# A change to a kernel

A Trainium2 kernel in raw Bass. Each change is traced through the code before it is run; then its result is given, and at the end why.

## The inputs

From the reference program:

~~~python
kernel_name = 'mk_flamingo_gated_d1_seqx_r2_a8a510'
~~~

The reference program's inputs, by name, type and shape:

~~~text
x: float32 [2, 2048, 512]
ctx_1024: float32 [2, 154, 512]
g_xattn: float32 [1]
g_ffn: float32 [1]
L0_ffn_gate_w: float32 [8, 512]
L0_ffn_expert_w: float32 [8, 512, 512]
~~~

## The kernel

This version passes the check below. Parts that the changes do not touch are left out, as marked.

~~~python
from contextlib import ExitStack
import concourse.bass as bass
from concourse import mybir
ALU = mybir.AluOpType
ACT = mybir.ActivationFunctionType
F32 = mybir.dt.float32
BF16 = mybir.dt.bfloat16
F16 = mybir.dt.float16
U32 = mybir.dt.uint32
I32 = mybir.dt.int32
AX = mybir.AxisListType
P = 128
BIG = 1e30
EPS = 1e-5
def flamingo_block(nc, x_d, ctx_d, gx_d, gf_d, gate_d, exp_d, out_d):
    B, T, C = x_d.shape
    S = ctx_d.shape[1]
    E = gate_d.shape[0]
    CH = C // P
    NT = B * T // P
    GT = 4
    NG = NT // GT
    GW = GT * P
    GB = NG // B
    ORDER = [b * GB + g for g in (0, GB - 1, 1, GB - 2) for b in range(B)]
    SM = P
# ... lines 27 to 35 stand in the diff
    W1 = W + 1
    TW = W1 + 5
    WORD = TW // 2 - 1
# ... lines 39 to 46 stand in the diff
    NC = -(-NS // CS)
# ... lines 48 to 53 left out
    SR3 = 96
    K = 2
    TB = NT // B
    KT = K * TB
    JT = KT + E - 1
    assert B == 2 and T >= P
    NX = GT
    UX = 4
    UY = 8
    UP = 2
    AHEAD = 11
    SEQ = [(0, j) for j in range(AHEAD)]
# ... lines 66 to 70 left out
    IDS, PARTS = 1, 3
    SETS = IDS + PARTS + 1
    LAST = E + 1
    G = E + 1
    x2_d = [nc.dram_tensor(f"x2_rows{b}", (T, C), F32, kind="Internal").ap() for b in range(B)]
    dist_d = nc.dram_tensor("dist_rows", (ROWS, T), F32, kind="Internal").ap()
    stop_d = nc.dram_tensor("stops", (P, NS), F32, kind="Internal").ap()
    with ExitStack() as ctx:
        def sb(name, shape, dt=F32):
            return ctx.enter_context(nc.sbuf_tensor(name, shape, dt))
        def sem(name):
            return ctx.enter_context(nc.semaphore(name))
        psum = ctx.enter_context(nc.psum_tensor("psum", [P, 8, 512], F32))
        x = sb("tokens", [P, NT, C])
        big = sb("big", [P, CH, B * T])
# ... lines 86 to 94 stand in the diff
        half = NT * C // 2
# ... lines 96 to 122 left out
        turnm, turnr = early[:, 0:HP], early[:, HP:2 * HP]
# ... lines 124 to 127 left out
        (cls, size, per, base, leave, inner, edge, outer, blk, sign, offs, offj, starts, inlane, jv, jcol) = (
            lv[:, k:k + 1] for k in range(16))
        last = sb("last_rows", [P, NB])
        flips = sb("flips", [P, P // 2])
        aab = sb("aab", [P, B])
# ... lines 133 to 136 left out
        cgx = sb("ctx_gate", [P, B, G])
# ... lines 138 to 144 stand in the diff
        side = sb("side", [P, B])
# ... lines 146 to 149 left out
        bigtile = prow[32:32 + PAD, :].bitcast(F32)[:, 0:T]
        ident = sb("ident", [P, P])
# ... lines 152 to 163 stand in the diff
        eps = sb("eps", [P, 1])
        gates = sb("gates", [P, 2])
# ... lines 166 to 179 stand in the diff
        stopr = work[:, 0:2, :].rearrange("p k c -> p (k c)")[:, 0:2 * (P + 160)].rearrange("p (k r) -> p k r", k=2)
        dsq, dst = work[:, 0:2, :], work[:, 2:4, :]
        gwT = sb("gwT", [P, CH, G])
        sc = sb("sc", [P, 4, NT])
        ssq, sd2 = bb, auxs
# ... lines 185 to 191 stand in the diff
            .rearrange("p (t e) -> p t e", e=E) for k in range(2))
        order = rf[:, NT * E + TB * G + 2 * TB * E:NT * E + TB * G + 3 * TB * E].rearrange("p (e t) -> p e t", e=E)
        tops = rf[:, NT * E + TB * G + 3 * TB * E:NT * E + TB * G + 3 * TB * E + 3 * TB].rearrange(
# ... lines 195 to 215 left out
        sl = NT * E + TB * G + 3 * TB * E + 3 * TB
# ... lines 217 to 229 left out
        earlier = sb("earlier", [P, P], BF16)
        onesq = sb("onesq", [P, P], BF16)
# ... lines 232 to 256 left out
        s_x = [sem(f"x_in{g}") for g in range(NG)]
        s_ctx = sem("ctx_in")
        s_ctr = sem("ctx_rest_in")
        s_gates = sem("gates_in")
        s_pad = sem("pads_out")
        s_const = sem("consts")
        s_pc = sem("pool_chain")
        s_vc = sem("dve_chain")
# ... lines 265 to 285 stand in the diff
        s_do = [sem(f"dist_out{i}") for i in range(2)]
# ... lines 287 to 293 left out
        s_code = sem("codes_laid")
# ... lines 295 to 301 left out
        s_w = [sem(f"expert_in{i}") for i in range(2)]
# ... lines 303 to 306 left out
        s_gc = sem("gate_centred")
        s_gt2 = sem("gate_turned")
        s_gwc = sem("gateT_copied")
        s_cg = sem("ctx_gate_summed")
# ... lines 311 to 319 stand in the diff
        s_fill = sem("entries_filled")
# ... lines 321 to 363 left out
        exp_v = exp_d.rearrange("e (k p) c -> e p k c", p=P)
        def seg(b, h):
            return PAD + (2 * b + h) * SEG
        def skewed(b, h, s0, n):
            row = seg(b, h) - (NB - 1) + s0
            at = dist_d[row:row + n, (NB - 1) * W:NB * W]
            return bass.AP(at.tensor, at.offset, [[T - W, NB], [T, n], [1, W]])
        def tile_of(t):
            return x[:, bass.ds(t, 1), :].rearrange("p o c -> p (o c)")
        def column_of(a, t, j):
# ... lines 374 to 381 stand in the diff
        SQUARED = [[], [], [16, 17], [18, 19], [20, 21, 22], [23, 24, 25], [26, 27], [28, 29, 30], [31]]
# ... lines 383 to 386 left out
        def bank(t):
# ... lines 388 to 393 stand in the diff
            for k in range(2 * B + 1):
                sp.dma_start(dist_d[k * SEG:k * SEG + PAD, :], bigtile[:, :]).then_inc(s_pad, 16)
            def distances_out(u):
                b, h, g = UNITS[u]
                at = (GB - 1 - g if h else g) * GW
                sp.wait_ge(s_dd, u + 1)
# ... lines 400 to 406 stand in the diff
                    sp.wait_ge(s_row, (k - DR + 1) * CS)
                for h in range(2):
                    for b in range(B):
# ... lines 410 to 428 stand in the diff
                sp.dma_start(x[:, GT * g:GT * g + GT, :], x_v[g]).then_inc(s_x[g], 16)
            sp.wait_ge(s_stop, 2)
            sp.dma_start(stop_d[:, :], stops[:, :]).then_inc(s_so, 16)
            sp.wait_ge(s_so, 16)
            for h in range(2):
                for b in range(B):
                    q = (2 * h + b) * NB
                    at = stop_d[q:q + 1, 0 if h else NB - 1:NS]
# ... lines 437 to 454 left out
            for g in range(GB, NG):
                sp.wait_ge(s_x1, GT * (g + 1))
                sp.dma_start(out_v[g], x[:, GT * g:GT * g + GT, :]).then_inc(s_out[g], 16)
        @block.gpsimd
# ... lines 459 to 464 stand in the diff
            nc.gpsimd.memset(zeros[:, :], 0.0).then_inc(s_const, 1)
            nc.gpsimd.memset(onesq[:, :], 1.0).then_inc(s_pc, 1)
            nc.gpsimd.iota(lanei[:, 0:1], [[0, 1]], base=0, channel_multiplier=1).then_inc(s_const, 1)
# ... lines 468 to 484 left out
            for b in range(B):
                cols = flips[:, b * NB:(b + 1) * NB]
                nc.gpsimd.affine_select(out=cols, in_=cols, compare_op=ALU.not_equal, fill=1.0,
                                        base=1 - P // 2 - (b + 1) * NB, pattern=[[1, NB]],
                                        channel_multiplier=1).then_inc(s_const, 1)
            for q in range(2 * B):
                if q:
                    pool.wait_ge(s_pc, 6 + q)
                nc.gpsimd.affine_select(out=last[:, :], in_=last[:, :], compare_op=ALU.not_equal, fill=1.0,
                                        base=1 - (q + 1) * NB, pattern=[[1, NB]], channel_multiplier=1).then_inc(
# ... lines 495 to 509 stand in the diff
                           allow_small_or_imprecise_dtypes=True).then_inc(s_late, 1)
# ... lines 511 to 522 stand in the diff
                n += 1
                pool.wait_ge(s_ctxv, n)
                for p0, p1 in (((0, SR3),), ((32, 64), (64, SR3)), ((64, SR3),))[k]:
                    nc.gpsimd.tensor_copy(srs[p0:p1, :, 0:C], ar[p0:p1, :, :]).then_inc(s_ctxv, 1)
                    n += 1
                    pool.wait_ge(s_ctxv, n)
                if k < 2:
# ... lines 530 to 532 left out
                    nc.gpsimd.tensor_tensor(ar[p0:SR3, :, :], ar[p0:SR3, :, :], srs[p0:SR3, :, 0:C],
                                            ALU.subtract).then_inc(s_ctxv, 1)
                    n += 2
                    pool.wait_ge(s_ctxv, n)
# ... lines 537 to 542 stand in the diff
            nc.gpsimd.tensor_copy(itab[:, :, TW - 1], along(base)).then_inc(s_tabk, 1)
# ... lines 544 to 548 left out
            pool.wait_ge(s_cgc, 3)
            nc.gpsimd.iota(tilen[:, :, :], [[1, JT], [0, KT]], base=0, channel_multiplier=0,
                           allow_small_or_imprecise_dtypes=True).then_inc(s_late, 1)
            nc.gpsimd.iota(keep[:, :], [[0, E], [1, KT]], base=0, channel_multiplier=0,
# ... lines 553 to 559 stand in the diff
                n += 1
                pool.wait_ge(s_cgp, n)
                for p0, p1 in (((0, SR3),), ((32, 64), (64, SR3)), ((64, SR3),))[k]:
                    nc.gpsimd.tensor_copy(srs[p0:p1, :, C:C + G], cgr[p0:p1, :, :]).then_inc(s_cgp, 1)
# ... lines 564 to 621 left out
        def _(v):
            chain = [0]
            def link(ins):
                chain[0] += 1
                ins.then_inc(s_vc, 1)
# ... lines 627 to 633 stand in the diff
            for k in range(3):
# ... lines 635 to 646 left out
                link(v.memset(outer[q * NB:q * NB + 1, :], BIG))
# ... lines 648 to 691 stand in the diff
# ... lines 692 to 709 left out
# ... lines 710 to 717 stand in the diff
# ... lines 718 to 747 left out
            def spread(ap, dims):
                return bass.AP(ap.tensor, ap.offset, [ap.ap[0]] + dims)
# ... lines 750 to 808 left out
            link(v.tensor_scalar(y, owns, per, CODE, ALU.mult, ALU.subtract))
            v.tensor_scalar(ok, y, 0.0, None, ALU.is_gt)
            link(v.tensor_scalar(z, y, sign, offs, ALU.mult, ALU.add))
# ... lines 812 to 820 stand in the diff
            v.tensor_copy(stopr[hl, 1, H - 1:H], jcol[hl, :])
            v.tensor_copy(stopr[hi, 1, H + 1:S], stopr[hi, 0, H:S - 1])
            link(v.tensor_copy(stopr[hi, 1, H:H + 1], jcol[hi, :]))
            for k in range(2):
                ins = v.tensor_copy(stopr[:, k, 160:160 + SR3].rearrange("p (j r) -> p j r", j=3)[:, :, 0:SR],
# ... lines 826 to 834 left out
            def cells(b, half, between=lambda: None):
# ... lines 836 to 844 left out
# ... lines 845 to 851 stand in the diff
            def lnk(ins):
                ln[0] += 1
                ins.then_inc(s_gt, 1)
# ... lines 855 to 861 left out
            def scales(b):
                ts = slice(b * TB, (b + 1) * TB)
                v.wait_ge(s_sd2, b + 1)
                lnk(v.reciprocal(rs2[:, ts], sd2[:, ts]))
                v.tensor_tensor(sc[:, 0, ts], sc[:, 0, ts], rs2[:, ts], ALU.mult).then_inc(s_dif, 1)
# ... lines 867 to 873 stand in the diff
                lnk(v.tensor_tensor(logit[:, :, :], ug[:, :, 0:E], xgs[:, ts, :], ALU.add))
                v.scalar_tensor_tensor(nm2[:, ts], ug[:, :, E], -1.0, mv[:, ts, 0], ALU.mult,
                                       ALU.subtract).then_inc(s_m2, 1)
# ... lines 877 to 1023 left out
# ... lines 1024 to 1030 stand in the diff
                              ctx_d[:, SM:S, :].rearrange("b p c -> p b c")).then_inc(s_ctr, 16)
            act.dma_start(gates[:, 0:1], bass.AP(gx_d.tensor, gx_d.offset, [[0, P], [1, 1]])).then_inc(s_gates, 16)
            act.dma_start(gates[:, 1:2], bass.AP(gf_d.tensor, gf_d.offset, [[0, P], [1, 1]])).then_inc(s_gates, 16)
            def roots(i):
                g = ORDER[i]
                act.wait_ge(s_stat, GT * (i + 1))
                if i == 0:
                    act.wait_ge(s_eps, 1)
                nc.scalar.activation(std[:, GT * g:GT * g + GT], mv[:, GT * g:GT * g + GT, 1], ACT.Sqrt,
                                     bias=eps[:, 0:1]).then_inc(s_std, 1)
            def context_turned(n):
# ... lines 1042 to 1065 stand in the diff
                                     accum_out=gmean[:, :]).then_inc(s_gc, 1)
                act.wait_ge(s_gc, 1)
# ... lines 1068 to 1085 stand in the diff
                if h:
# ... lines 1087 to 1139 stand in the diff
                got = psum[0:G, 3, 0:B * S]
                nc.scalar.mul(cgT[:, :, 0:SM], got.rearrange("p (b r) -> p b r", b=B)[:, :, 0:SM],
                              tgates[0:G, 0:1]).then_inc(s_cgc, 1)
                for b in range(B):
                    rest = psum[0:G, 3, b * S + SM:b * S + SM + 1]
                    nc.scalar.mul(cgT[:, b, SM:SM + SR3].rearrange("p (k r) -> p k r", k=3)[:, :, 0:SR],
                                  bass.AP(rest.tensor, rest.offset, [rest.ap[0], [0, 3], [1, SR]]),
                                  tgates[0:G, 0:1]).then_inc(s_cgc, 1)
# ... lines 1148 to 1155 stand in the diff
            def table(c):
# ... lines 1157 to 1161 left out
            def keep_last(s):
# ... lines 1163 to 1165 left out
                    act.wait_ge(s_mm, 2 * (m - MR + 1))
# ... lines 1167 to 1173 stand in the diff
                table(c)
# ... lines 1175 to 1243 left out
            for n in range(NSEQ):
# ... lines 1245 to 1258 left out
                if n == len(SQUARED) - 1:
# ... lines 1260 to 1349 stand in the diff
                    pe.wait_ge(s_w[e % 2], 16 * (e // 2 + 1))
                if n >= 2:
                    pe.wait_ge(s_wc, n - 1)
                for k in range(GT):
                    ins = nc.tensor.transpose(psum[:, n % 2, k * P:(k + 1) * P],
# ... lines 1355 to 1368 left out
            def keep_last(s):
# ... lines 1370 to 1373 left out
                nc.tensor.matmul(psum[0:P // 2, 7, 0:W], flips[:, :], mrow[:, m % MR, :],
# ... lines 1375 to 1382 stand in the diff
                            rows = aT[:, b, c, 0:H] if h == 0 else aT[:, b, c, H:S][:, ::-1]
                            ins = nc.tensor.matmul(psum[0:G, 3, b * S + h * H:b * S + (h + 1) * H], gwT[:, c, :], rows,
                                                   start=(c == 0), stop=(c == CH - 1))
                ins.then_inc(s_cg, 1)
            def ctx_gate_turn():
                pe.wait_ge(s_cgc, 3)
                for b in range(B):
                    nc.tensor.transpose(psum[:, 3, 320 + b * G:320 + (b + 1) * G], cgT[:, b, 0:SM], ident[0:G, 0:G])
# ... lines 1391 to 1402 stand in the diff
                    keep_last(s)
# ... lines 1404 to 1408 left out
# ... lines 1409 to 1417 stand in the diff
                                ident[0:P // 2, 0:P // 2]).then_inc(s_bestp, 1)
# ... lines 1419 to 1421 left out
            for a, at in enumerate((0, 160)):
                for k in range(2):
                    lo = (2 * a + k) * B
                    ins = nc.tensor.matmul(psum[:, 4, lo:lo + B], stopr[:, k, at:at + P], side[:, :],
                                           start=True, stop=True)
            ins.then_inc(s_end, 1)
# ... lines 1428 to 1434 stand in the diff
                    pe.wait_ge(s_p, 2 * (t // (TB // 2) + 1))
# ... lines 1436 to 1438 left out
                to = (t % TB) * 3 * G
# ... lines 1440 to 1544 left out
_OUTS = [((2, 2048, 512), 'float32')]
# ... lines 1546 to 1561 left out
    got = tuple(r.results[0][f"out_{i}_dram"] for i in range(len(_OUTS)))
    return got[0]
~~~

## The check

Each version is built for the chip and then run in the instruction-level simulator with its race detector on. The run must end, and the outputs must be finite and agree with the reference within bounds. A version can fail by a data race, a semaphore race, a deadlock, NaN or inf, wrong values, a read of memory that it has not written, or a refusal by the build. The simulator fills memory that was never written with NaN and refuses most reads of bytes that still belong to an earlier tile.

## Change 1, to the kernel above

~~~diff
--- before.py
+++ after.py
@@ -27,9 +27,7 @@
     SR = S - SM
     H = S // 2
     assert S == 2 * H and GB == 4
-    UNITS = [(b, g // 2, g) for g in (0, 3, 1, 2) for b in range(B)]
-    UNITS += [(b, h, g) for h, g in ((0, 2), (1, 1)) for b in range(B)]
-    UNITS += [(b, h, g) for h, g in ((0, 3), (1, 0)) for b in range(B)]
+    UNITS = [(i % B, h, ORDER[i] % GB) for i in range(NG) for h in range(2)]
     NU = len(UNITS)
     NB = 32
     W = T // NB
@@ -39,8 +37,7 @@
     NS = H + NB - 1
     PAD = NB
     HP = 80
-    GP = 96
-    HG = GP + E
+    SG = S + E
     SEG = HP + PAD
     ROWS = 2 * B * SEG + PAD
     CS = 8
@@ -86,9 +83,6 @@
         xT = big
         expT = big[:, :, :].rearrange("p c n -> p (c n)").rearrange("p (e c d) -> p e c d", e=E, c=CH)
         prow = sb("prow", [P, 2 * B * T], BF16)
-        BK = 3 * B * GT
-        bbT = prow[0:BK, 0:NG // 2 * P].rearrange("p (j n) -> p j n", n=P)
-        pick = prow[0:BK, NG // 2 * P:NG // 2 * P + B * GT * HP].rearrange("p (k m) -> p k m", m=HP)
         pmain = prow[:, 0:B * T].rearrange("p (b t) -> p b t", b=B)
         prest = prow[:, B * T:2 * B * T].rearrange("p (b t) -> p b t", b=B)
         flat = x[:, :, :].rearrange("p t c -> p (t c)")
@@ -138,7 +132,6 @@
         cgr = sb("ctx_gate_rest", [SR3, B, G])
         gmean = sb("gate_means", [P, 1])[64:64 + E, :]
         stops = flat[:, half + (2 * NS + 1) * TW // 2:half + (2 * NS + 1) * TW // 2 + NS]
-        xg = prow[GP:HG, :].bitcast(F32)
         gw = prow[64:64 + E, :].bitcast(F32)[:, 0:C]
         cgT = flat[0:G, dlo + DR * CS * W1:dlo + DR * CS * W1 + B * (SM + SR3)].rearrange("p (b r) -> p b r", b=B)
         assert B * (SM + SR3) <= C and dlo + DR * CS * W1 + C <= half and (2 * NS + 1) * TW // 2 + NS <= half
@@ -152,12 +145,13 @@
         ones = sb("ones", [1, P])
         am = sb("am", [P, B, C])
         ar = sb("ar", [P, B, C])
-        SA = H + HG
-        aTf = sb("aT", [P, max(B * CH * SA, C + JT * KT // 2 + K * TB * E)])
-        aT = aTf[:, 0:B * CH * SA].rearrange("p (b c n) -> p b c n", b=B, c=CH)
+        aTf = sb("aT", [P, max(B * CH * SG, C + JT * KT // 2 + K * TB * E)])
+        aT = aTf[:, 0:B * CH * SG].rearrange("p (b c n) -> p b c n", b=B, c=CH)
         junk = aTf[:, 0:C]
-        aam = sb("aam", [P, B])
-        aar = sb("aar", [SR, B])
+        cst = sb("ctx_stats", [P, 2, B, 6])
+        cmv = sb("ctx_moments", [P, 2, B, 2])
+        aa = sb("ctx_norms", [P, 2, B])
+        aam, aar = aa[:, 0, :], aa[0:SR, 1, :]
         auxs = sb("aux", [P, NT])
         sm = sb("sm", [P, B, 3, C + G], BF16)
         srs = sb("srs", [SR3, B, C + G], BF16)
@@ -166,14 +160,15 @@
         tgates = sb("tgates", [P, 2])
         stagef = sb("stage", [P, 2 * GT * C])
         stage = stagef[:, :].rearrange("p (h k c) -> p h k c", h=2, k=GT)
+        ctxc = stage[:, 0, :, :]
+        sq = stagef[:, GT * C:GT * C + 2 * GT * SG].rearrange("p (r k n) -> p r k n", r=2, k=GT)
         x2 = stagef[:, :].rearrange("p (n c) -> p n c", c=C)
         st6 = sb("st6", [P, NT, 6])
         mv = sb("mv", [P, NT, 2])
         std = sb("std", [P, NT])
         rstd = sb("rstd", [P, NT])
         bb = sb("bb", [P, NT])
-        bb3 = sb("bb_pieces", [P, NG // 2, BK])
-        bbp = sb("bb_piece", [P, 3, B, GT], BF16)
+        xgs = sb("x_gate", [P, NT, E])
         work = sb("work", [P, 4, GW])
         tmpq = work[:, 2, 0:3 * NS].rearrange("p (k s) -> p k s", k=3)
         held = work[:, 2:4, :].rearrange("p k c -> p (k c)").bitcast(F16).rearrange("p (k c) -> p k c", k=2)
@@ -185,7 +180,6 @@
         rs2 = sb("rs2", [P, NT])
         nm2 = sb("nm2", [P, NT])
         af, rf = (a[:, :, :].rearrange("p b c -> p (b c)") for a in (am, ar))
-        xgs = rf[:, 0:NT * E].rearrange("p (t e) -> p t e", e=E)
         ug = rf[:, NT * E:NT * E + TB * G].rearrange("p (t e) -> p t e", e=G)
         logit, seen = (
             rf[:, NT * E + TB * G + k * TB * E:NT * E + TB * G + (k + 1) * TB * E]
@@ -265,21 +259,20 @@
         s_ac = sem("act_chain")
         s_zero = sem("rest_rows_zeroed")
         s_ctxv = sem("ctx_parts")
+        s_ident = sem("identity_set")
+        s_cc = sem("ctx_centred")
+        s_aam = sem("ctx_norms")
         s_aab = sem("ctx_norms_turned")
-        s_aTz = sem("ctxT_tail_zeroed")
         s_eps = sem("eps_set")
         s_edge = sem("wave_border_set")
         s_aTp = sem("ctx_transposed")
         s_aT = sem("ctxT_copied")
         s_stat = sem("stats")
         s_std = sem("std")
-        s_xn = sem("xn")
-        s_bb = sem("bb")
         s_tr = sem("tr")
         s_tra = sem("tr_copied")
-        s_bbp = sem("bb_rows")
-        s_bbr = sem("bb_rows_copied")
-        s_pick = sem("bb_pick_set")
+        s_d1 = sem("products_by_token")
+        s_ev = sem("squares_by_token")
         s_d2 = sem("d2")
         s_dq = sem("dq")
         s_dd = sem("dd")
@@ -311,9 +304,7 @@
         s_cgw = sem("ctx_gate_weights")
         s_cgc = sem("ctx_gate_copied")
         s_cgp = sem("ctx_gate_pieces")
-        s_xgr = sem("x_gate_rows")
-        s_xg = sem("x_gate_turned")
-        s_xgs = sem("x_gate_scaled")
+        s_xgs = sem("x_gate_kept")
         s_lfill = sem("lane_numbers_laid")
         s_word = sem("word")
         s_next = sem("neighbour_word")
@@ -374,8 +365,10 @@
             return a[:, bass.ds(t, 1), j:j + 1].rearrange("p o c -> p (o c)")
         left = [min(q + 1, NB - 1) for q in range(NB)]
         right = [max(q - 1, 0) for q in range(NB)]
-        CONSTS = 17
-        TR = (0, 1, 5, 6)
+        CONSTS = 16
+        AHEADS = 4
+        TR = (0, 1, 2, 3)
+        AT = (4, 5, 6, 7)
         CG_AT = 0
         RING = (4, 5, 0, 1, 2, 3)
         AR = len(RING)
@@ -388,6 +381,7 @@
             return RING[t % AR] if t < TB else LATE[t - TB]
         @block.sync
         def _(sp):
+            sp.dma_start(am[:, :, :], ctx_d[:, 0:SM, :].rearrange("b p c -> p b c")).then_inc(s_ctx, 16)
             for g in ORDER:
                 sp.dma_start(x[:, GT * g:GT * g + GT, :], x_v[g]).then_inc(s_x[g], 16)
             sp.wait_ge(s_const, CONSTS)
@@ -400,7 +394,7 @@
                 sp.dma_start(dist_d[seg(b, h):seg(b, h) + HP, at:at + GW], dst[0:HP, u % 2, :]).then_inc(s_do[u % 2], 16)
             def chunk(k):
                 n = min(CS, NS - k * CS)
-                units = min(NU, 4 * (k + 1))
+                units = NU // 2 if k == 0 else NU
                 for i in range(2):
                     sp.wait_ge(s_do[i], 16 * (units // 2))
                 if k >= DR:
@@ -410,19 +404,15 @@
                         q = (2 * h + b) * NB
                         sp.dma_start(dring[q:q + NB, k % DR, 0:n, 1:W1], skewed(b, h, k * CS, n)).then_inc(
                             s_dr[k % DR], 16)
-            for u in range(7):
+            for u in range(NU // 2):
                 distances_out(u)
             sp.wait_ge(s_pad, 16 * (2 * B + 1))
-            sp.wait_ge(s_xn, GT * 7)
+            sp.wait_ge(s_tr, CH * (NG - 1))
+            sp.wait_ge(s_stat, GT * (NG - 1))
             chunk(0)
-            distances_out(7)
-            chunk(1)
-            for u in range(8, 12):
+            for u in range(NU // 2, NU):
                 distances_out(u)
-            chunk(2)
-            for u in range(12, NU):
-                distances_out(u)
-            for k in range(3, NC):
+            for k in range(1, NC):
                 chunk(k)
             sp.wait_ge(s_fill, len(FILLS))
             for g in range(GB):
@@ -459,6 +449,9 @@
         def _(pool):
             nc.gpsimd.memset(ar[0:SR3, :, :], 0.0).then_inc(s_zero, 1)
             nc.gpsimd.memset(ident[:, :], 0.0).then_inc(s_pc, 1)
+            pool.wait_ge(s_pc, 1)
+            nc.gpsimd.affine_select(out=ident[:, :], in_=ident[:, :], compare_op=ALU.not_equal, fill=1.0, base=0,
+                                    pattern=[[-1, P]], channel_multiplier=1).then_inc(s_ident, 1)
             for a in (turnm, turnr, flips, last):
                 nc.gpsimd.memset(a[:, :], 0.0).then_inc(s_pc, 1)
             nc.gpsimd.memset(ones[:, :], 1.0).then_inc(s_const, 1)
@@ -495,15 +488,6 @@
                     s_pc if q < 2 * B - 1 else s_const, 1)
             nc.gpsimd.affine_select(out=earlier[:, :], in_=onesq[:, :], compare_op=ALU.is_gt, fill=0.0, base=0,
                                     pattern=[[1, P]], channel_multiplier=-1).then_inc(s_const, 1)
-            nc.gpsimd.affine_select(out=ident[:, :], in_=ident[:, :], compare_op=ALU.not_equal, fill=1.0, base=0,
-                                    pattern=[[-1, P]], channel_multiplier=1).then_inc(s_const, 1)
-            one = onesq[0:BK, 0:1]
-            nc.gpsimd.affine_select(out=pick, in_=bass.AP(one.tensor, one.offset, [one.ap[0], [0, B * GT], [0, HP]]),
-                                    compare_op=ALU.is_ge, fill=0.0, base=0, pattern=[[-3, B * GT], [0, HP]],
-                                    channel_multiplier=1).then_inc(s_pick, 1)
-            pool.wait_ge(s_pick, 1)
-            nc.gpsimd.affine_select(out=pick, in_=pick, compare_op=ALU.is_ge, fill=0.0, base=2,
-                                    pattern=[[3, B * GT], [0, HP]], channel_multiplier=-1).then_inc(s_pick, 1)
             nc.gpsimd.iota(ticks[:, :], [[1, HT]], base=0, channel_multiplier=0,
                            allow_small_or_imprecise_dtypes=True).then_inc(s_late, 1)
             nc.gpsimd.iota(numbers[:, :, :], [[0, K], [P, TB]], base=0, channel_multiplier=1,
@@ -511,12 +495,8 @@
             nc.gpsimd.iota(down[:, :], [[-1, E]], base=E, channel_multiplier=0,
                            allow_small_or_imprecise_dtypes=True).then_inc(s_late, 1)
             nc.gpsimd.memset(gwT[:, :, E], 1.0 / C).then_inc(s_late, 1)
-            pool.wait_ge(s_tr, CH * NG)
-            pool.wait_ge(s_xn, NT)
-            pool.wait_ge(s_ctx, 16)
-            pool.wait_ge(s_ctr, 48)
-            pool.wait_ge(s_ac, 2 * B)
-            pool.wait_ge(s_aT, 2 * B)
+            pool.wait_ge(s_cc, 2)
+            pool.wait_ge(s_aam, 1)
             n = 0
             for k in range(3):
                 nc.gpsimd.tensor_copy(sm[:, :, k, 0:C], am[:, :, :]).then_inc(s_ctxv, 1)
@@ -537,6 +517,8 @@
             def along(a):
                 return bass.AP(a.tensor, a.offset, [a.ap[0], [0, NS]])
             pool.wait_ge(s_lane, 1)
+            pool.wait_ge(s_tr, CH * NG)
+            pool.wait_ge(s_stat, NT)
             nc.gpsimd.memset(itab[:, :, 0], 0.0).then_inc(s_tabk, 1)
             nc.gpsimd.tensor_copy(itab[:, :, 1], along(leave)).then_inc(s_tabk, 1)
             nc.gpsimd.memset(itab[:, :, W + 2:TW - 1], 0.0).then_inc(s_tabk, 1)
@@ -553,7 +535,7 @@
                            allow_small_or_imprecise_dtypes=True).then_inc(s_late, 1)
             pool.wait_ge(s_late, 6)
             nc.gpsimd.tensor_scalar(keep[:, :], keep[:, :], 1.0, None, ALU.min).then_inc(s_late, 1)
-            pool.wait_ge(s_cgc, 5)
+            pool.wait_ge(s_cgc, 7)
             n = 0
             for k in range(3):
                 nc.gpsimd.tensor_copy(sm[:, :, k, C:C + G], cgx[:, :, :]).then_inc(s_cgp, 1)
@@ -627,7 +609,6 @@
                 v.wait_ge(s_vc, chain[0])
             v.memset(eps[:, :], EPS).then_inc(s_eps, 1)
             v.memset(bigtile[:, :], BIG).then_inc(s_const, 1)
-            v.memset(aT[:, :, :, S:SA], 0.0).then_inc(s_aTz, 1)
             link(v.memset(edge, BIG))
             for q in range(2 * B):
                 link(v.memset(edge[q * NB:q * NB + NB - 1, :], 0.0))
@@ -648,44 +629,70 @@
             for q in range(2 * B):
                 b = q % B
                 v.memset(side[q * NB:(q + 1) * NB, b:b + 1], 1.0)
-            def stats(i, ks):
+            def ctx_centred(r):
+                a = am if r == 0 else ar[0:SR3, :, :]
+                n = P if r == 0 else SR3
+                if r == 0:
+                    v.wait_ge(s_ctx, 16)
+                else:
+                    v.wait_ge(s_ctr, 48)
+                for b in range(B):
+                    ins = v.bn_stats(cst[0:n, r, b, :], a[:, b, :])
+                link(ins)
+                for b in range(B):
+                    ins = v.bn_aggr(cmv[0:n, r, b, :], cst[0:n, r, b, :])
+                link(ins)
+                for b in range(B):
+                    ins = v.tensor_scalar(ctxc[0:n, 2 * r + b, :], a[:, b, :], cmv[0:n, r, b, 0:1], None, ALU.subtract)
+                ins.then_inc(s_cc, 1)
+            def ctx_norms():
+                link(v.tensor_tensor(aa[:, :, :], cmv[:, :, :, 0], cmv[:, :, :, 0], ALU.mult))
+                link(v.tensor_tensor(aa[:, :, :], aa[:, :, :], cmv[:, :, :, 1], ALU.add))
+                v.tensor_scalar(aa[:, :, :], aa[:, :, :], float(C), None, ALU.mult).then_inc(s_aam, 1)
+            def stats(i):
                 g = ORDER[i]
+                sl = slice(GT * g, GT * g + GT)
                 v.wait_ge(s_x[g], 16)
-                for k in ks:
+                for k in range(GT):
                     ins = v.bn_stats(st6[:, GT * g + k, :], x[:, GT * g + k, :])
-                if ks[-1] == GT - 1:
-                    link(ins)
-                    for k in range(GT):
-                        v.bn_aggr(mv[:, GT * g + k, :], st6[:, GT * g + k, :]).then_inc(s_stat, 1)
-            def norm(i):
+                link(ins)
+                for k in range(GT):
+                    ins = v.bn_aggr(mv[:, GT * g + k, :], st6[:, GT * g + k, :])
+                    ins.then_inc(s_stat, 1)
+                v.wait_ge(s_stat, GT * (i + 1))
+                link(v.tensor_scalar(bb[:, sl], mv[:, sl, 1], EPS, None, ALU.add))
+                link(v.reciprocal(bb[:, sl], bb[:, sl]))
+                link(v.tensor_scalar(bb[:, sl], bb[:, sl], -float(C) * EPS, float(C), ALU.mult, ALU.add))
+            def squares_by_token(i):
                 g = ORDER[i]
                 sl = slice(GT * g, GT * g + GT)
                 v.wait_ge(s_std, i + 1)
                 link(v.reciprocal(rstd[:, sl], std[:, sl]))
                 if i >= 2:
-                    v.wait_ge(s_tr, CH * (i - 1))
+                    v.wait_ge(s_d2, 2 * (i - 1))
                 for k in range(GT):
                     t = GT * g + k
-                    v.tensor_scalar(stage[:, i % 2, k, :], x[:, t, :], mv[:, t, 0:1], rstd[:, t:t + 1],
-                                    ALU.subtract, ALU.mult).then_inc(s_xn, 1)
-            def by_batch(a):
-                return a.rearrange("p (b t) -> p b t", b=B)
-            def squared_norms(j):
-                ts = slice(GT * ORDER[2 * j], GT * ORDER[2 * j] + GT)
-                var = mv[:, :, :].rearrange("p (b t) k -> p b t k", b=B)[:, :, ts, 1]
-                rs, aux, bbs = by_batch(rstd[:, :])[:, :, ts], by_batch(auxs[:, :])[:, :, ts], by_batch(bb[:, :])[:, :, ts]
-                link(v.tensor_tensor(aux, var, rs, ALU.mult))
-                link(v.scalar_tensor_tensor(bbs, aux, float(C), rs, ALU.mult, ALU.mult))
-                for k in range(3):
-                    link(v.tensor_copy(bbp[:, k, :, :], bbs))
-                    if k < 2:
-                        link(v.tensor_tensor(bbs, bbs, bbp[:, k, :, :], ALU.subtract))
-                v.tensor_copy(bb3[:, j, :].rearrange("p (b t k) -> p k b t", k=3, b=B), bbp[:, :, :, :]).then_inc(s_bb, 1)
-            for i in range(NG):
-                stats(i, range(GT))
-                norm(i)
-                if i % 2:
-                    squared_norms(i // 2)
+                    got = psum[:, 4 + k // 2, k % 2 * SG:(k % 2 + 1) * SG]
+                    if k % 2 == 0:
+                        v.wait_ge(s_d1, GT * i + k + 2)
+                    v.tensor_scalar(sq[:, i % 2, k, :], got, rstd[:, t:t + 1], bb[:, t:t + 1],
+                                    ALU.mult, ALU.add).then_inc(s_ev, 1)
+                    if k % 2:
+                        v.tensor_copy(xgs[:, t - 1:t + 1, :],
+                                      psum[:, 4 + k // 2, 0:2 * SG].rearrange("p (k n) -> p k n", n=SG)[:, :, S:SG]).then_inc(
+                            s_xgs, 1)
+            v.memset(cmv[:, :, :, :], 0.0).then_inc(s_vc, 1)
+            chain[0] += 1
+            v.wait_ge(s_vc, chain[0])
+            ctx_centred(0)
+            ctx_centred(1)
+            ctx_norms()
+            for i in range(3):
+                stats(i)
+            for i in range(AHEADS):
+                squares_by_token(i)
+                if i + 3 < NG:
+                    stats(i + 3)
             v.wait_ge(s_const, CONSTS)
             v.tensor_copy(columns[:, :], counting[:, 1:W1])
             link(v.tensor_scalar(third[:, :], thirds[:, :], 0.0, None, ALU.is_ge))
@@ -710,8 +717,12 @@
             for k, f in enumerate((1.0, -0.5, -4.0 * W)):
                 ins = v.tensor_scalar(eye[:, k, :], ident[:, :], f, None, ALU.mult)
             ins.then_inc(s_lane, 1)
+            for i in range(AHEADS, NG):
+                squares_by_token(i)
+                if i + 3 < NG:
+                    stats(i + 3)
             dedge = flat[:, dlo:dlo + DR * CS * W1].rearrange("p (n w) -> p n w", w=W1)[:, :, 0]
-            v.wait_ge(s_xn, NT)
+            v.wait_ge(s_tr, CH * NG)
             link(v.memset(dedge, 0.0))
             link(v.tensor_scalar(dedge, dedge, edge, None, ALU.add))
             for s in range(NS):
@@ -812,9 +823,6 @@
             link(v.scalar_tensor_tensor(ok, y, float(W1), ok, ALU.is_le, ALU.mult))
             v.tensor_tensor(stops[0:P // 2, :], z[0:P // 2, :], ok[0:P // 2, :], ALU.mult).then_inc(s_stop, 1)
             v.tensor_tensor(stops[P // 2:P, :][:, ::-1], z[P // 2:P, :], ok[P // 2:P, :], ALU.mult).then_inc(s_stop, 1)
-            v.wait_ge(s_xg, 1)
-            v.tensor_tensor(xgs[:, :, :], psum[:, 2, 0:NT * E].rearrange("p (t e) -> p t e", e=E),
-                            spread(std[:, 0:1], [[1, NT], [0, E]]), ALU.mult).then_inc(s_xgs, 1)
             hi = slice(P // 2, P)
             v.wait_ge(s_si, 16 * 2 * B)
             v.tensor_copy(stopr[hl, 1, 0:H - 1], stopr[hl, 0, 1:H])
@@ -845,7 +853,7 @@
                 for k, rows in enumerate((pmain, prest)):
                     v.wait_ge(s_held, n + k + 1)
                     v.tensor_tensor(rows[:, b, cols], held[:, k, :], ticks[:, :], ALU.is_equal).then_inc(s_p, 1)
-            v.wait_ge(s_ac, 2 * B + 1)
+            v.wait_ge(s_ac, 1)
             cells(0, 0)
             cells(0, 1)
             ln = [0]
@@ -867,7 +875,7 @@
             def choose(b, between=lambda: None):
                 ts = slice(b * TB, (b + 1) * TB)
                 v.wait_ge(s_u, TB * (b + 1))
-                v.wait_ge(s_xgs, 1)
+                v.wait_ge(s_xgs, 2 * NG)
                 v.tensor_reduce(ug[:, :, :], psum[:, 6, 0:TB * 3 * G].rearrange("p (t j e) -> p t e j", j=3, e=G),
                                 AX.X, ALU.add).then_inc(s_ur, 1)
                 v.wait_ge(s_ur, b + 1)
@@ -1024,7 +1032,6 @@
         @block.scalar
         def _(act):
             act.dma_start(gw[:, :], gate_d).then_inc(s_gin, 16)
-            act.dma_start(am[:, :, :], ctx_d[:, 0:SM, :].rearrange("b p c -> p b c")).then_inc(s_ctx, 16)
             act.wait_ge(s_zero, 1)
             for k in range(3):
                 act.dma_start(ar[32 * k:32 * k + SR, :, :],
@@ -1042,24 +1049,14 @@
                 b, r = n % B, n // B
                 act.wait_ge(s_aTp, n + 1)
                 lo, cnt = (0, SM) if r == 0 else (SM, SR)
-                got = psum[:, 2 + n % 2, 0:CH * cnt].rearrange("p (c i) -> p c i", c=CH)
+                got = psum[:, AT[n], 0:CH * cnt].rearrange("p (c i) -> p c i", c=CH)
                 if r == 0:
                     nc.scalar.mul(aT[:, b, :, 0:H], got[:, :, 0:H], -2.0)
                 nc.scalar.mul(aT[:, b, :, S + H - lo - cnt:S + H - max(lo, H)][:, :, ::-1],
                               got[:, :, max(lo, H) - lo:cnt], -2.0).then_inc(s_aT, 1)
-            def context_norms():
-                for a, aa, n in ((am, aam, SM), (ar, aar, SR)):
-                    if n == SM:
-                        act.wait_ge(s_ctx, 16)
-                    else:
-                        act.wait_ge(s_ctr, 48)
-                    for b in range(B):
-                        nc.scalar.activation(dst[0:n, 0, :], a[0:n, b, :], ACT.Square,
-                                             accum_out=aa[0:n, b:b + 1]).then_inc(s_ac, 1)
-                        act.wait_ge(s_ac, (b + 1) + (B if n == SR else 0))
             def context_norms_turned():
                 act.wait_ge(s_aab, 1)
-                nc.scalar.copy(aab[0:HP, :], psum[0:HP, 7, 0:B]).then_inc(s_aab, 1)
+                nc.scalar.copy(aab[0:HP, :], psum[0:HP, 7, P:P + B]).then_inc(s_aab, 1)
             def gate_centred():
                 act.wait_ge(s_gin, 16)
                 nc.scalar.activation(dst[64:64 + E, 1, :], gw[:, :], ACT.Copy, scale=-1.0 / C,
@@ -1068,18 +1065,14 @@
                 nc.scalar.activation(gw[:, :], gw[:, :], ACT.Identity, bias=gmean[:, 0:1]).then_inc(s_gc, 1)
             def gate_turned():
                 act.wait_ge(s_gt2, 1)
-                act.wait_ge(s_aTz, 1)
-                got = psum[:, 7, 64:64 + CH * E].rearrange("p (c e) -> p c e", c=CH)
+                got = psum[:, 6, P:P + CH * E].rearrange("p (c e) -> p c e", c=CH)
                 for b in range(B):
-                    nc.scalar.copy(aT[:, b, :, H + GP:H + HG], got).then_inc(s_gwc, 1)
+                    nc.scalar.copy(aT[:, b, :, S:SG], got).then_inc(s_gwc, 1)
                 nc.scalar.copy(gwT[:, :, 0:E], got).then_inc(s_gwc, 1)
             def copy(i, c):
                 g = ORDER[i]
                 act.wait_ge(s_tr, CH * i + c + 1)
                 nc.scalar.copy(xT[:, c, g * GW:(g + 1) * GW], psum[:, TR[c], :]).then_inc(s_tra, 1)
-            def bb_row(j):
-                act.wait_ge(s_bbp, j + 1)
-                nc.scalar.copy(bbT[:, j, :], psum[0:BK, 4, 0:P]).then_inc(s_bbr, 1)
             def distances(u):
                 b, h, g = UNITS[u]
                 act.wait_ge(s_d2, u + 1)
@@ -1087,53 +1080,49 @@
                     act.wait_ge(s_aab, 2)
                 if u >= 2:
                     act.wait_ge(s_dd, u - 1)
-                nc.scalar.activation(dsq[0:HP, u % 2, :], psum[0:HP, 2 + u % 2, :], ACT.Relu,
+                nc.scalar.activation(dsq[0:HP, u % 2, :], psum[0:HP, 6 + u % 2, :], ACT.Relu,
                                      bias=(aab if h else aam)[0:HP, b:b + 1]).then_inc(s_dq, 1)
                 act.wait_ge(s_dq, u + 1)
                 if u >= 2:
                     act.wait_ge(s_do[u % 2], 16 * (u // 2))
                 to = dst[0:HP, u % 2, :]
                 nc.scalar.activation(to[:, ::-1] if h else to, dsq[0:HP, u % 2, :], ACT.Sqrt).then_inc(s_dd, 1)
-                if h:
-                    at = (b * GB + g) * GW
-                    nc.scalar.copy(xg[:, at:at + GW], psum[GP:HG, 2 + u % 2, :]).then_inc(s_xgr, 1)
+            gate_centred()
             roots(0)
             for n in range(B):
                 context_turned(n)
-            for i in range(NG):
+            for c in range(CH):
+                copy(0, c)
+            for n in range(B, 2 * B):
+                context_turned(n)
+            roots(1)
+            for i in range(1, NG):
                 for c in range(CH):
                     copy(i, c)
-                if i == 0:
-                    for n in range(B, 2 * B):
-                        context_turned(n)
+                if i == 1:
+                    gate_turned()
+                    context_norms_turned()
                 if i + 1 < NG:
                     roots(i + 1)
-                else:
-                    for e in range(2):
-                        act.dma_start(stage[:, e, :, :], exp_v[e]).then_inc(s_w[e], 16)
-                if i == 0:
-                    context_norms()
-                    gate_centred()
-                if i % 2:
-                    bb_row(i // 2)
-                if i >= 1:
-                    distances(i - 1)
-                if i == 1:
-                    context_norms_turned()
-                if i == 2:
-                    gate_turned()
+                if i >= 2:
+                    for h in range(2):
+                        distances(2 * (i - 2) + h)
+            act.dma_start(stage[:, 0, :, :], exp_v[0]).then_inc(s_w[0], 16)
             def codes_laid(k):
                 if k == 0:
-                    act.wait_ge(s_xn, NT)
+                    act.wait_ge(s_stat, NT)
                     act.wait_ge(s_lane, 1)
                 n0, n1 = k * (NS + 1) // 4, (k + 1) * (NS + 1) // 4
                 nc.scalar.copy(words[:, n0:n1, 0:W1 + 1], bass.AP(codes[:, :].tensor, codes[:, :].offset,
                                                                   [codes[:, :].ap[0], [0, n1 - n0], [1, W1 + 1]])).then_inc(
                     s_code, 1)
-            for u in range(NG - 1, NU):
+            for u in range(NU - 4, NU):
                 distances(u)
-                if u >= NG + 1 and u < NG + 5:
-                    codes_laid(u - NG - 1)
+                if u % 2 == 0:
+                    codes_laid((u - NU + 4) // 2)
+            act.dma_start(stage[:, 1, :, :], exp_v[1]).then_inc(s_w[1], 16)
+            for k in (2, 3):
+                codes_laid(k)
             def ctx_gate():
                 act.wait_ge(s_cg, 1)
                 act.wait_ge(s_cgw, 1)
@@ -1148,8 +1137,10 @@
             def ctx_gate_rows():
                 act.wait_ge(s_cg, 2)
                 for to, n, at in ((cgx, P, 320), (cgr, SR3, 352)):
-                    nc.scalar.mul(to[:, :, :].rearrange("p b e -> p (b e)"), psum[0:n, 3, at:at + B * G],
+                    nc.scalar.mul(to[:, :, 0:E], psum[0:n, 3, at:at + B * G].rearrange("p (b e) -> p b e", e=G)[:, :, 0:E],
                                   -0.5).then_inc(s_cgc, 1)
+                for r, (to, n) in enumerate(((cgx, P), (cgr, SR3))):
+                    nc.scalar.mul(to[:, :, E], cmv[0:n, r, :, 0], tgates[0:n, 0:1]).then_inc(s_cgc, 1)
             def expert_in(n):
                 act.wait_ge(s_wt, n + 1)
                 nc.scalar.copy(expT[:, n // CH, n % CH, :], psum[:, n % 2, :]).then_inc(s_wc, 1)
@@ -1167,7 +1158,7 @@
                 nc.scalar.mul(mrow[:, m % MR, :], rring[:, s % RR, 1:W1], last[:, m:m + 1]).then_inc(s_mk, 1)
             act.wait_ge(s_gates, 32)
             nc.scalar.activation(tgates[:, :], gates[:, :], ACT.Tanh).then_inc(s_ac, 1)
-            act.wait_ge(s_ac, 2 * B + 1)
+            act.wait_ge(s_ac, 1)
             for c in range(NC):
                 for s in range(max(H - 1, c * CS), min(NS, (c + 1) * CS)):
                     keep_last(s)
@@ -1260,90 +1251,75 @@
                     shares(1)
         @block.tensor
         def _(pe):
-            pe.wait_ge(s_const, CONSTS)
-            pe.wait_ge(s_ctx, 16)
             def context(n):
                 b, r = n % B, n // B
-                if n == B:
-                    pe.wait_ge(s_ctr, 48)
-                a, cnt = (am, SM) if r == 0 else (ar, SR)
-                if n >= 2:
-                    pe.wait_ge(s_aT, n - 1)
+                pe.wait_ge(s_cc, r + 1)
+                cnt = SM if r == 0 else SR
                 for c in range(CH):
-                    ins = nc.tensor.transpose(psum[:, 2 + n % 2, c * cnt:(c + 1) * cnt], a[0:cnt, b, c * P:(c + 1) * P],
+                    ins = nc.tensor.transpose(psum[:, AT[n], c * cnt:(c + 1) * cnt], ctxc[0:cnt, n, c * P:(c + 1) * P],
                                               ident[0:cnt, 0:cnt])
                 ins.then_inc(s_aTp, 1)
             def context_norms():
-                pe.wait_ge(s_ac, 2 * B)
-                nc.tensor.matmul(psum[0:HP, 7, 0:B], turnm[:, :], aam[:, :], start=True, stop=False)
-                nc.tensor.matmul(psum[0:HP, 7, 0:B], turnr[0:SR, :], aar[:, :], start=False, stop=True).then_inc(s_aab, 1)
+                pe.wait_ge(s_const, CONSTS)
+                pe.wait_ge(s_aam, 1)
+                nc.tensor.matmul(psum[0:HP, 7, P:P + B], turnm[:, :], aam, start=True, stop=False)
+                nc.tensor.matmul(psum[0:HP, 7, P:P + B], turnr[0:SR, :], aar, start=False, stop=True).then_inc(s_aab, 1)
             def gate():
                 pe.wait_ge(s_gc, 2)
-                pe.wait_ge(s_aab, 2)
+                pe.wait_ge(s_aT, 2 * B)
                 for k in range(CH):
-                    ins = nc.tensor.transpose(psum[:, 7, 64 + k * E:64 + (k + 1) * E], gw[:, k * P:(k + 1) * P],
+                    ins = nc.tensor.transpose(psum[:, 6, P + k * E:P + (k + 1) * E], gw[:, k * P:(k + 1) * P],
                                               ident[64:64 + E, 64:64 + E])
                 ins.then_inc(s_gt2, 1)
             def transposes(i):
-                pe.wait_ge(s_xn, GT * (i + 1))
+                g = ORDER[i]
+                pe.wait_ge(s_x[g], 16)
                 for c in range(CH):
                     if i:
                         pe.wait_ge(s_tra, CH * (i - 1) + c + 1)
                     for k in range(GT):
                         ins = nc.tensor.transpose(psum[:, TR[c], k * P:(k + 1) * P],
-                                                  stage[:, i % 2, k, c * P:(c + 1) * P], ident[:, :])
+                                                  x[:, GT * g + k, c * P:(c + 1) * P], ident[:, :])
                     ins.then_inc(s_tr, 1)
-            def bb_turn(j):
-                pe.wait_ge(s_bb, j + 1)
-                if j:
-                    pe.wait_ge(s_bbr, j)
-                nc.tensor.transpose(psum[0:BK, 4, 0:P], bb3[:, j, :], ident[:, :]).then_inc(s_bbp, 1)
-            def products(u, turn=None):
-                b, h, g = UNITS[u]
-                j = ORDER.index(b * GB + g) // 2
-                at = (b * GB + g) * GW
-                if u >= 2:
-                    pe.wait_ge(s_dq, u - 1)
-                    was = sum(h for _, h, _ in UNITS[:u - 1])
-                    if was:
-                        pe.wait_ge(s_xgr, was)
-                m = HG if h else HP
-                if h:
-                    pe.wait_ge(s_gwc, B)
-                to = psum[:, 2 + u % 2, :]
-                for c in range(CH):
-                    ins = nc.tensor.matmul(to[0:m, :], aT[:, b, c, h * H:h * H + m], xT[:, c, at:at + GW],
-                                           start=(c == 0), stop=(c == CH - 1))
-                    if c == 0 and turn is not None:
-                        bb_turn(turn)
-                    if c == CH - 2:
-                        if turn is not None or u == 0:
-                            pe.wait_ge(s_bbr, j + 1)
-                        if u == 0:
-                            pe.wait_ge(s_pick, 2)
-                        for k in range(GT):
-                            nc.tensor.matmul(to[0:HP, k * P:(k + 1) * P], pick[:, b * GT + k, :], bbT[:, j, :],
-                                             start=False, stop=False)
-                ins.then_inc(s_d2, 1)
+            def products(i):
+                b, at = ORDER[i] // GB, ORDER[i] * GW
+                pe.wait_ge(s_tra, CH * (i + 1))
+                for k in range(GT):
+                    if i and k % 2 == 0:
+                        pe.wait_ge(s_ev, GT * (i - 1) + k + 2)
+                        pe.wait_ge(s_xgs, 2 * (i - 1) + k // 2 + 1)
+                    to = psum[:, 4 + k // 2, k % 2 * SG:(k % 2 + 1) * SG]
+                    for c in range(CH):
+                        ins = nc.tensor.matmul(to, xT[:, c, at + k * P:at + (k + 1) * P], aT[:, b, c, :],
+                                               start=(c == 0), stop=(c == CH - 1))
+                    ins.then_inc(s_d1, 1)
+            def turned_back(i):
+                pe.wait_ge(s_ev, GT * (i + 1))
+                for h in range(2):
+                    if i:
+                        pe.wait_ge(s_dq, 2 * (i - 1) + h + 1)
+                    for k in range(GT):
+                        ins = nc.tensor.transpose(psum[0:HP, 6 + h, k * P:(k + 1) * P], sq[:, i % 2, k, h * H:h * H + HP],
+                                                  ident[:, :])
+                    ins.then_inc(s_d2, 1)
+            pe.wait_ge(s_ident, 1)
             for n in range(B):
                 context(n)
             transposes(0)
             for n in range(B, 2 * B):
                 context(n)
-            pe.wait_ge(s_aT, 2 * B)
-            pe.wait_ge(s_aTz, 1)
-            for i in range(1, NG + 1):
-                if i < NG:
-                    transposes(i)
-                else:
-                    pe.wait_ge(s_tra, CH * NG)
-                products(i - 1, i // 2 if i % 2 else None)
-                if i == 1:
-                    context_norms()
-                if i == 2:
-                    gate()
-            for u in range(NG, NU):
-                products(u)
+            transposes(1)
+            gate()
+            context_norms()
+            pe.wait_ge(s_gwc, B + 1)
+            pe.wait_ge(s_aab, 2)
+            for i in range(NG):
+                products(i)
+                if i:
+                    turned_back(i - 1)
+                if i + 2 < NG:
+                    transposes(i + 2)
+            turned_back(NG - 1)
             def expert_turn(n):
                 e, c = n // CH, n % CH
                 if c == 0:
@@ -1375,8 +1351,6 @@
                                  start=(m == 0), stop=(m == NB - 1)).then_inc(s_mm, 1)
             def ctx_gate():
                 pe.wait_ge(s_late, 4)
-                pe.wait_ge(s_gwc, B + 1)
-                pe.wait_ge(s_dq, NU)
                 for b in range(B):
                     for h in range(2):
                         for c in range(CH):
@@ -1391,12 +1365,8 @@
                     ins = nc.tensor.transpose(psum[0:SR3, 3, 352 + b * G:352 + (b + 1) * G], cgT[:, b, SM:SM + SR3],
                                               ident[0:G, 0:G])
                 ins.then_inc(s_cg, 1)
-            def x_gate(t):
-                ins = nc.tensor.transpose(psum[:, 2, t * E:(t + 1) * E], xg[:, t * P:(t + 1) * P],
-                                          ident[GP:HG, GP:HG])
-                if t == NT - 1:
-                    ins.then_inc(s_xg, 1)
-            pe.wait_ge(s_tra, CH * NG)
+            pe.wait_ge(s_dq, NU)
+            pe.wait_ge(s_xgs, 2 * NG)
             pe.wait_ge(s_lane, 1)
             for c in range(NC):
                 for s in range(max(H - 1, c * CS), min(NS, (c + 1) * CS)):
@@ -1409,9 +1379,6 @@
                 if c < E:
                     for n in range(CH):
                         expert_turn(CH * c + n)
-                else:
-                    for t in range(6 * (c - E), min(6 * (c - E) + 6, NT)):
-                        x_gate(t)
             pe.wait_ge(s_best, 1)
             nc.tensor.transpose(psum[0:1, 4, P:P + 2 * NB], best[0:P // 2, 0:1], ident[0:P // 2, 0:P // 2])
             nc.tensor.transpose(psum[0:1, 4, P + 2 * NB:P + 4 * NB], best[0:P // 2, 1:2],
@@ -1428,7 +1395,6 @@
             pe.wait_ge(s_ctxv, 11)
             pe.wait_ge(s_cgp, 11)
             pe.wait_ge(s_wc, CH * E)
-            pe.wait_ge(s_xgs, 1)
             def gated(t):
                 b = t // TB
                 if t % (TB // 2) == 0:
~~~

### Trace

1. Hunks in order.
- `UNITS` becomes u = 2i+h; `SG = S + E`; `bbT`, `pick`, `xg`, `bb3` go.
- `aT` is SG wide; new `cst`, `cmv`, `aa`; `ctxc` = `stage[:, 0]`, `sq` inside `stage[:, 1]`; `xgs` gets its own tensor.
- Semaphores: new `s_ident`, `s_cc`, `s_aam`, `s_d1`, `s_ev`; `s_xn` and others go. `CONSTS` 16, `TR` banks 0-3, `AT` banks 4-7.
- SP: loads `am`; chunk waits change.
- Pool: `ident` first; context pieces earlier; x waits move to `itab`; `s_cgc` 7.
- DVE: `ctx_centred`, `ctx_norms`, `stats`, `squares_by_token`; `s_ac` 1, `s_xgs` 16.
- ACT: new banks and order, expert loads, column E from `cmv`.
- PE: transposes raw `x`; `products` in banks 4-5, `turned_back` in 6-7.

2. Sizes. B=2, C=512, CH=4, NT=32, NG=8, ORDER=[0,4,3,7,1,5,2,6], NU=16. `expT` gives E·4·512 = 16384, so E=8. The removed `x_gate` needed six chunks past E, so NC≥14, NS≥105, H≥74. Bank 3 holds `b * S` below 320, so S≤160 and SG≤168. Two products take at most 336 of 512 columns. `sq` takes at most 1344 of 2048 elements. `h * H + HP` = H+80 ≤ 2H+8 holds for H≥72. SBUF grows by about half a KiB; the total cannot be formed.

3. Constants. The `ident` select leaves `s_const`: 17−1 = 16. Its memset still raises `s_pc`, so `6 + q` is unchanged, and `wait_ge(s_pc, 1)` has one possible increment. PE waits `s_ident`. DVE reads `ident` for `eye` after `s_d1` waits, which follow that PE wait.

4. Is every new name written before it is read? `cmv` is memset whole and waited on; `ctx_norms` reads all 128 partitions after the linked `bn_aggr`s. `ar[0:SR3]` is zeroed, ACT waits `s_zero` before its loads, DVE waits `s_ctr` 48. `ctxc` slot `2 * r + b` equals n in `context(n)`, guarded by `s_cc` r+1. `aT`: 0:H and S+H−128:S come from r=0, H:S+H−128 from r=1, S:SG from `gate_turned`. No gap remains, so the tail memset can go. `bb` and `rstd` are linked before `squares_by_token` uses them.

5. Banks 4-7 at the start. `gate` waits `s_aT` 4 before writing bank 6. That wait also precedes `context_norms` (bank 7) and `products(0)` (banks 4, 5). `s_gwc` 3 and `s_aab` 2 come before the loop, so ACT has left banks 6 and 7 when `turned_back(0)` writes them.

6. Banks 4-5 in the loop. The Trainium skill, "PSUM — Partial Sum Buffer", says two engines on one bank and quadrant collide even at disjoint columns. DVE at i=0, k=0 waits `s_d1` 2, so both groups of bank 4 are complete; k=2 waits 4. PE at i=1, k=0 waits `s_ev` 2 and `s_xgs` 1; k=2 waits 4 and 2. At i=7 the pairs are 26/13 and 28/14. Each pair covers all three DVE reads of that bank. `start=True` at k=1 clears the bank's bits, but group k=0 has issued its last matmul, and only bits are cleared.

7. Banks 6-7 and `sq`. `turned_back(i)` waits `s_ev` 4(i+1), then `s_dq` 2(i−1)+h+1, the Relu of the unit that last read bank 6+h (i=7: 13, 14). `distances(u)` reads bank 6+u%2 = 6+h after `s_d2` u+1. DVE reuses `sq[:, i % 2]` after `s_d2` 2(i−1): at i=2 that is 2, both halves of group 0. Banks 0-3 keep the `s_tr`/`s_tra` handshake.

8. Is there a cycle? PE: `products(0)` needs `s_tra` 4 and step 5's waits, all raised by ACT at i≤1 with only earlier PE work behind them. ACT i=2: `copy(2)` needs `transposes(2)`, issued after `products(0)`; `roots(3)` needs `stats(3)`, after `squares(0)`; `distances(0,1)` needs `turned_back(0)`, after `products(1)`, which needs `squares(0)` and `s_tra` 8. ACT i=6: `roots(7)` needs `stats(7)`, after `squares(4)`, which needs `products(4)`, `s_std` 5 and `s_d2` 6, all reachable from ACT i≤4. ACT i=7: `distances(10)` needs `s_do[0]` 80, so SP must pass `s_tr` 28 and `s_stat` 28. `transposes(6)` is issued at PE i=4 and `stats(6)` after `squares(3)`. The waits inside lines 692-709 are left out. The printed waits form no cycle.

9. Chunks. In `skewed`, chunk 0 finds real rows only in column blocks 0-7, columns 0:512. These come from (h=0, g=0) and (h=1, g=3), which are in units 0-7; the wait is 64 on each `s_do`. Later chunks wait for 128. ACT waits `s_do[u % 2]` 16·(u//2) before rewriting `dst`, so one DMA is in flight per semaphore.

10. Scratch inside `x`. Its readers are now `bn_stats` and the PE transposes. The assert puts the ring below `half`, in groups 0-3, all among ORDER[0..6]; `s_tr` 28 and `s_stat` 28 cover them. `itab` waits `s_tr` 32 and `s_stat` 32. `codes_laid(0)` waits `s_stat` 32 and follows `copy(7, 3)`, which waited `s_tr` 32. `dedge` waits `s_tr` 32 after linked stats. The lane section now runs before `squares(4)`; where its tensors lie is in lines left out.

11. `stage` and `am`/`ar`. Expert 0 overwrites `ctxc` after ACT waited `s_aTp` 4. Expert 1 overwrites `sq` after `distances(15)` waited `s_d2` 16. Pool alters `am` and `ar` after `s_cc` 2, raised by their last reader.

12. Removed PE waits. `s_tra` 32 is now in `products(7)`. `s_gwc` 3 and `s_dq` 16 stand earlier. `s_xgs` 1 guarded bank 2, which DVE no longer reads for the gate; `s_xgs` 16 and `s_ev` 32 free banks 4-5. `s_ac` loses four increments, so 5 becomes 1 at both printed waits. `s_cgc` is 3+2+2 = 7.

13. Values. a·(x−m) = (a−ā)·x, so `got * rstd` is −2a·xn. `bb` = C − C·EPS/(var+EPS) = |xn|². `aa` = C(mean²+var) = Σa². The old `xgs` was gw·xn·std, which for centred gw equals gw·x, the raw columns S:SG. Centring leaves the context gate columns 0:E unchanged; column E was −0.5·tg·(−2·mean) = tg·mean, as now written. For h=1, rows H..79 carry gate columns; Relu then Sqrt keeps them finite, and they lie past the H real rows. Operands are fp32 with one PSUM input per DVE instruction, and Pool touches no PSUM.

14. Weighing. No printed line gives a fault. The riskiest new access is PE rewriting bank 4 or 5 while DVE still copies `xgs`; `pe.wait_ge(s_xgs, 2 * (i - 1) + k // 2 + 1)` closes it. What stays open is the unseen placement of the lane tensors, the SBUF total, and rounding near discrete choices. The version is expected to pass.

Verdict before the run: it passes the check (chance of passing: 72 in 100).

### Result

The version passed the check.

## Why change 1 passed

A near version failed with a data race:

~~~text
PsumBankConflict: PSUM bank conflict (core 0): Activation READ(psum) and the earlier PE WRITE(psum) both use PSUM bank 6, partitions 0-31, and nothing orders them: the earlier instruction is PE instruction #36 and engine Activation is only synchronized with PE instructions through #28.
Prior Instruction I-4372 :  PE Matmult out=[dt.float32@psum_set+3224:[[4096, 128], [1, 8]]] in=[dt.float32@ident_set+8256:[[128, 8], [1, 8]], dt.float32@prow_set+262528:[[4096, 8], [1, 128]]] start_tensor_calc=True stop_tensor_calc=True is_transpose=True tile_size=(32, 128) tile_position=(64, 0)  update:S[gate_turned]++1
[cut]
~~~

From that version to this one:

~~~diff
--- before.py
+++ after.py
@@ -674,5 +674,6 @@
                     t = GT * g + k
                     got = psum[:, 4 + k // 2, k % 2 * SG:(k % 2 + 1) * SG]
-                    v.wait_ge(s_d1, GT * i + k + 1)
+                    if k % 2 == 0:
+                        v.wait_ge(s_d1, GT * i + k + 2)
                     v.tensor_scalar(sq[:, i % 2, k, :], got, rstd[:, t:t + 1], bb[:, t:t + 1],
                                     ALU.mult, ALU.add).then_inc(s_ev, 1)
@@ -1095,10 +1096,11 @@
             for n in range(B, 2 * B):
                 context_turned(n)
-            gate_turned()
-            context_norms_turned()
             roots(1)
             for i in range(1, NG):
                 for c in range(CH):
                     copy(i, c)
+                if i == 1:
+                    gate_turned()
+                    context_norms_turned()
                 if i + 1 < NG:
                     roots(i + 1)
@@ -1265,5 +1267,5 @@
             def gate():
                 pe.wait_ge(s_gc, 2)
-                pe.wait_ge(s_aTp, 2 * B)
+                pe.wait_ge(s_aT, 2 * B)
                 for k in range(CH):
                     ins = nc.tensor.transpose(psum[:, 6, P + k * E:P + (k + 1) * E], gw[:, k * P:(k + 1) * P],
@@ -1307,8 +1309,7 @@
             for n in range(B, 2 * B):
                 context(n)
+            transposes(1)
             gate()
             context_norms()
-            transposes(1)
-            pe.wait_ge(s_aT, 2 * B)
             pe.wait_ge(s_gwc, B + 1)
             pe.wait_ge(s_aab, 2)
~~~

The tightest place is bank 6 at the start. With `AT = (4, 5, 6, 7)`, `context(2)` writes bank 6 and ACT's `context_turned(2)` reads it. `gate` then transposes into `psum[:, 6, P + k * E:P + (k + 1) * E]`. The offset 3224 in I-4372 is 6·512 + 128 + 3·8, the last transpose of `gate`, the one that raises `gate_turned`.

The near version had `pe.wait_ge(s_aTp, 2 * B)` in `gate`. PE raises `s_aTp` itself, so that wait shows only that the context transposes finished and gives no order with ACT's read. The message's counts fix the reader. In the near version PE issues 4 + 4 + 16 + 4 = 28 transposes through `context(2)`, then four in `context(3)` and four in `gate`, ending at #36. ACT synchronized only through #28 has waited on `s_aTp` 3, so the read is in `context_turned(2)`.

This version waits on `pe.wait_ge(s_aT, 2 * B)`. ACT raises `s_aT` on the last `mul` of each `context_turned`, so at 4 it has left banks 4 to 7.

The rule comes from the message and from the Trainium skill, "PSUM — Partial Sum Buffer": two engines on one bank and quadrant collide even at disjoint columns, and a colliding read mostly returns wrong data.

By the same rule DVE waits on `s_d1` `GT * i + k + 2`, so both products of a bank finish before it reads. The near version's `k + 1` would likely have conflicted in bank 4 (not run). The simulator pass settles nothing about the chip.

The trace in hindsight. The forecast was right. Step 5 decided it: it named `gate` waiting on `s_aT` 4 before writing bank 6, the line the near version lacked. Step 6 closed banks 4 and 5 with the `s_d1` wait. Step 14 ranked the `s_xgs` wait as the riskiest access, while the recorded fault lay at step 5's wait. Step 2 inferred E=8 and only bounded H and S; the message's `[1, 8]` agrees with E=8. Steps 8 and 10 rested on left-out lines. The pass settles the SBUF total, the placement of the lane tensors and the rounding, for these inputs in the simulator.

To carry over. When a change gives a PSUM bank a second PE writer while ACT or DVE still reads it, check that the wait before the write proves the reader's read complete, as `s_aT` 4 does here, and not only PE's own work. Disjoint columns of the same bank and quadrant give no protection.
